# A change to a kernel

A Trainium2 kernel in raw Bass. Each change is traced through the code before it is run; then its result is given, and at the end why.

## The inputs

From the reference program:

~~~python
kernel_name = 'mk_xattn_ffn_d4_seqx_r8_8577d0'
~~~

The reference program's inputs, by name, type and shape:

~~~text
x: float32 [8, 128, 256]
ctx_2048: float32 [8, 128, 256]
mask_Bx1x2048_fk1: float32 [8, 1, 256]
mask_BxS2_ik0: int32 [8, 128]
L0_xattn_Wh: float32 [2, 128, 128]
L0_xattn_wg_w: float32 [256, 256]
L0_xattn_wo_w: float32 [256, 256]
L0_xattn_gn_gamma: float32 [256]
L0_xattn_gn_beta: float32 [256]
L0_ffn_w_fc: float32 [1024, 256]
L0_ffn_w_proj: float32 [256, 1024]
L1_xattn_Wq: float32 [128, 128]
L1_xattn_bq: float32 [128]
L1_xattn_Wk: float32 [128, 128]
L1_xattn_bk: float32 [128]
L1_xattn_Wv: float32 [128, 128]
L1_xattn_bv: float32 [128]
L1_ffn_weight: float32 [256, 256]
L1_ffn_gate_w: float32 [8, 256]
L1_ffn_A_w: float32 [8, 16, 256]
L1_ffn_B_w: float32 [8, 256, 16]
L2_xattn_Wq: float32 [256, 256]
L2_xattn_Wk: float32 [256, 256]
L2_xattn_Wv: float32 [256, 256]
L2_ffn_w_router: float32 [8, 256]
L2_ffn_wg: float32 [8, 640, 256]
L2_ffn_wu: float32 [8, 640, 256]
L2_ffn_wd: float32 [8, 256, 640]
L2_ffn_sg: float32 [2, 640, 256]
L2_ffn_su: float32 [2, 640, 256]
L2_ffn_sd: float32 [2, 256, 640]
L3_xattn_Wq: float32 [256, 256]
L3_xattn_bq: float32 [256]
L3_xattn_Wk: float32 [256, 256]
L3_xattn_bk: float32 [256]
L3_xattn_Wv: float32 [256, 256]
L3_xattn_bv: float32 [256]
L3_xattn_Wo: float32 [256, 256]
L3_xattn_bo: float32 [256]
L3_xattn_ln_gamma: float32 [256]
L3_xattn_ln_beta: float32 [256]
L3_xattn_residual_scale: float32 []
L3_ffn_gate_w: float32 [8, 256]
L3_ffn_w_gate: float32 [8, 256, 176]
L3_ffn_w_up: float32 [8, 256, 176]
L3_ffn_w_down: float32 [8, 176, 256]
L3_ffn_shgate_w: float32 [256]
L3_ffn_shw_gate: float32 [256, 352]
L3_ffn_shw_up: float32 [256, 352]
L3_ffn_shw_down: float32 [352, 256]
~~~

## The kernel

This version passes the check below. Parts that the changes do not touch are left out, as marked.

~~~python
from contextlib import ExitStack
import numpy as np
import concourse.bass as bass
from concourse import mybir
F32 = mybir.dt.float32
BF16 = mybir.dt.bfloat16
I32 = mybir.dt.int32
U32 = mybir.dt.uint32
ALU = mybir.AluOpType
ACT = mybir.ActivationFunctionType
AX = mybir.AxisListType
B, S, D = 8, 128, 256
P = 128
DC = D // P
N = B * S
HALF = N // 2
# ... lines 17 to 28 left out
L2_H, L2_HD = 32, 8
RMS_EPS = 1e-6
# ... lines 31 to 37 left out
        self.engine, self.semaphore, self.count = engine, semaphore, 0
    def mark(self, instruction):
        self.count += 1
        instruction.then_inc(self.semaphore, 1)
    def settle(self):
        self.engine.wait_ge(self.semaphore, self.count)
def over_batches(row, n=B):
    return row.unsqueeze(1).to_broadcast([row.shape[0], n, row.shape[1]])
def over_last(cols, k):
    return cols.unsqueeze(2).to_broadcast([cols.shape[0], cols.shape[1], k])
# ... lines 48 to 61 left out
def rstd_on_pool(nc, pool, T, var_ready, rstd_ready, n=1):
# ... lines 63 to 82 left out
        self.scale = self.SC[:, 8:12]
# ... lines 84 to 108 left out
def l0_attention(nc, T, sem):
# ... lines 110 to 112 left out
    step, half_set, var_ready, rstd_ready, xn_ready = map(sem, ("l0a_step", "l0a_half_set", "l0a_var", "l0a_rstd", "l0a_xn"))
    ctx_turned, xn_turned, ctxT_ready, xnT_ready = map(sem, ("l0a_ctx_turned", "l0a_xn_turned", "l0a_ctxT", "l0a_xnT"))
    k_mm, q_mm, k_ready, q_ready, v_mm, v_ready = map(sem, ("l0a_k_mm", "l0a_q_mm", "l0a_k", "l0a_q", "l0a_v_mm", "l0a_v"))
# ... lines 116 to 118 left out
    X, PS = T.X, T.PS
    F = Fp8(T)
    WV = T.view(20544, 2048)
    MAGIC = T.view(14336, 2048)
    KT = T.view(0, L0_H * N).rearrange("p (h n) -> p h n", h=L0_H)
# ... lines 124 to 130 left out
    with nc.Block() as block:
        @block.sync
        def _(sp):
            for g in range(2):
                sp.dma_start(T.CTX[:, 4 * g:4 * g + 4, :],
                             T.dram["ctx"][4 * g:4 * g + 4].rearrange("b p d -> p b d")).then_inc(ctx_in, 16)
            sp.dma_start(T.Wh[:, :, :], T.dram["Wh"].rearrange("h d e -> d h e")).then_inc(wh_in, 16)
            sp.dma_start(T.wo[:, :, :], T.dram["wo"].rearrange("(c p) n -> p c n", c=DC)).then_inc(wo_in, 16)
            sp.dma_start(T.wfc[:, :, :], T.dram["wfcT"].rearrange("(c p) n -> p c n", c=DC)).then_inc(T.wfc_in, 16)
            sp.dma_start(T.wproj[:, :, :], T.dram["wprojT"].rearrange("(c p) n -> p c n", c=L0_FC)).then_inc(T.wproj_in, 16)
            sp.dma_start(T.slot_rows.rearrange("(t p) d -> p t d", p=P),
                         T.slot_zeros.unsqueeze(1).to_broadcast([P, SLOT_TILES, D])).then_inc(slots_zeroed, 16)
            sp.wait_ge(slots_zeroed, 16)
        @block.scalar
        def _(act):
# ... lines 146 to 173 left out
            for k in range(2 * DC):
                act.wait_ge(wy_turned, k + 1)
                nc.scalar.activation(WYT[:, k // 2, (k % 2) * HALF:(k % 2 + 1) * HALF], PS[:, 4 + k, :],
                                     ACT.Copy).then_inc(wyT_ready, 1)
# ... lines 178 to 183 stand in the diff
            nc.gpsimd.tensor_copy(T.ident16[:, :], T.ident[:, :]).then_inc(half_set, 1)
            pool.wait_ge(half_set, 2)
            rstd_on_pool(nc, pool, T, var_ready, rstd_ready, 2)
# ... lines 187 to 315 left out
def l0_ffn(nc, T, sem):
    step, var_ready, rstd_ready, xn_ready = map(sem, ("l0f_step", "l0f_var", "l0f_rstd", "l0f_xn"))
# ... lines 318 to 320 left out
    inv_ready, v_ready, h8_ready, proj_mm, x_done = map(sem, ("l0f_inv", "l0f_v", "l0f_h8", "l0f_proj_mm", "l0f_x"))
    X, PS = T.X, T.PS
# ... lines 323 to 328 left out
    F = Fp8(T)
# ... lines 330 to 332 left out
        def _(pool):
            rstd_on_pool(nc, pool, T, var_ready, rstd_ready, 1)
# ... lines 335 to 409 left out
PARTS = 3
# ... lines 411 to 415 left out
POS = D
PC = POS // P
GROUPS = 4
V_PITCH = P + L1_HD
def split_rest(nc, steps, whole, first, second, third, done):
    steps.mark(nc.vector.tensor_tensor(whole, whole, first, ALU.subtract))
    steps.settle()
    steps.mark(nc.vector.tensor_copy(second, whole))
    steps.settle()
    nc.vector.tensor_tensor(third, whole, second, ALU.subtract).then_inc(done, 1)
def l1_attention(nc, T, sem):
    step, var_ready, rstd_ready, xn_ready = map(sem, ("l1a_step", "l1a_var", "l1a_rstd", "l1a_xn"))
    w_in, mask_in, mask_turned, mask_ready, const_ready = map(sem, ("l1a_w_in", "l1a_mask_in", "l1a_mask_turned", "l1a_mask", "l1a_const"))
    k_mm, q_mm, v_mm, k_copied, q_copied, v_ready = map(sem, ("l1a_k_mm", "l1a_q_mm", "l1a_v_mm", "l1a_k_copied", "l1a_q_copied", "l1a_v"))
    k_split, q_split = map(sem, ("l1a_k_split", "l1a_q_split"))
    stack_in = [sem(f"l1a_stack_in{n}") for n in range(4)]
    k_written, q_written = sem("l1a_k_written"), [sem(f"l1a_q_written{n}") for n in range(4)]
# ... lines 433 to 439 stand in the diff
    at = [0]
    def take(cols, dt=F32):
        v = T.view(at[0], cols)
        at[0] += cols
        return v if dt == F32 else v.bitcast(dt)
# ... lines 445 to 452 left out
    Q = T.XN[:, :, :].rearrange("p b t -> p (b t)")
    KP = [take(B * POS // 2, BF16) for _ in range(PARTS)]
    QP = [take(B * POS // 2, BF16) for _ in range(PARTS)]
    STACK_COLS = L1_H * POS // 2
# ... lines 457 to 465 stand in the diff
    NEGF = ring[:, 0:B * POS]
    MX = take(B * L1_H * PC).rearrange("p (b k) -> p b k", b=B)
    MT = take(2 * P).rearrange("p (r t) -> p r t", r=2)
# ... lines 469 to 475 stand in the diff
    LEAD = STEPS_B + 4
    LAG = 2
    SCALE = float(L1_HD) ** -0.5
    with nc.Block() as block:
        @block.sync
        def _(sp):
# ... lines 482 to 487 left out
            def write_parts(parts, scratch, b, written):
                for i in range(PARTS):
                    sp.dma_start(scratch[b, i].rearrange("d h t -> h d t"),
                                 parts[i][:, b * POS:(b + 1) * POS]).then_inc(written, 16)
            def load_stacks(b):
# ... lines 493 to 495 left out
                for m in range(PARTS):
                    rows = slice(PARTS * L1_HD * m, PARTS * L1_HD * (m + 1))
# ... lines 498 to 530 left out
        def _(pool):
            rstd_on_pool(nc, pool, T, var_ready, rstd_ready)
            pool.wait_ge(rstd_ready, 1)
# ... lines 534 to 541 stand in the diff
                nc.gpsimd.tensor_tensor(ATT[:, b % 2, :], ATT[:, b % 2, :], MASKB[:, b, :], ALU.mult).then_inc(att_ready, 1)
                pool.wait_ge(att_ready, b + 1)
                nc.gpsimd.tensor_tensor(X[:, b, :], X[:, b, :], ATT[:, b % 2, :], ALU.add).then_inc(x_done, 1)
            pool.wait_ge(x_done, B)
# ... lines 546 to 637 left out
        def _(dve):
# ... lines 639 to 644 left out
            for p in range(4):
                dve.wait_ge(k_copied, 2 * p + 2)
                cols = slice(p * 512, (p + 1) * 512)
                split_rest(nc, steps, K[:, cols], KP[0][:, cols], KP[1][:, cols], KP[2][:, cols], k_split)
            for p in range(4):
                dve.wait_ge(q_copied, 2 * p + 2)
                cols = slice(p * 512, (p + 1) * 512)
# ... lines 652 to 658 stand in the diff
            for n in range(B * PC):
                dve.wait_ge(v_mm, n + 1)
# ... lines 661 to 663 left out
                target = VZ[n][:, :].rearrange("p (g x) -> p g x", x=V_PITCH)[:, :, 0:P].rearrange("p g (j r) -> p g j r", r=32)[:, :, :, 0:L1_HD]
# ... lines 665 to 720 left out
    steps.mark(nc.vector.scalar_tensor_tensor(out=R.scores, in0=R.onehot[:, 0], scalar=-1e30, in1=R.scores,
                                              op0=ALU.mult, op1=ALU.add))
    steps.settle()
    first_max(nc, steps, R.scores, R.top[:, 1, :], R.onehot[:, 1], R.tie, R.priority)
def combine(nc, steps, R, out, scale, done):
# ... lines 726 to 732 left out
    nc.vector.tensor_tensor(out, R.onehot[:, 0], R.onehot[:, 1], ALU.add).then_inc(done, 1)
def softmax_weights(nc, steps, dve, R, exp_ready):
    dve.wait_ge(exp_ready, 1)
    steps.mark(nc.vector.tensor_scalar(R.weight[:, 0, :], R.gap, 1.0, None, ALU.add))
    steps.settle()
    steps.mark(nc.vector.reciprocal(R.weight[:, 0, :], R.weight[:, 0, :]))
# ... lines 739 to 744 stand in the diff
        self.onehot = take(2 * B * EXPERTS).rearrange("p (k b e) -> p k b e", k=2, b=B)
# ... lines 746 to 751 left out
    def __init__(self, T, at=0):
        self.T, self.at = T, at
    def __call__(self, cols, dt=F32):
# ... lines 755 to 758 left out
def turn_xn(nc, pe, T, xn_ready, xn_turned, bank=0):
    for c in range(DC):
        for b in range(B):
            if c == 0:
                pe.wait_ge(xn_ready, b + 1)
            t = nc.tensor.transpose(T.PS[:, bank + 2 * c + b // 4, (b % 4) * P:(b % 4 + 1) * P],
                                    T.XN[:, b, c * P:(c + 1) * P], T.ident[:, :])
            if b % 4 == 3:
                t.then_inc(xn_turned, 1)
def copy_xnT(nc, act, T, xn_turned, xnT_ready, bank=0):
    for k in range(2 * DC):
        act.wait_ge(xn_turned, k + 1)
        nc.scalar.activation(T.XNT[:, k // 2, (k % 2) * HALF:(k % 2 + 1) * HALF], T.PS[:, bank + k, :],
                             ACT.Copy).then_inc(xnT_ready, 1)
def l1_ffn(nc, T, sem):
    step, var_ready, rstd_ready, xn_ready, xn_turned, xnT_ready = map(sem, ("l1f_step", "l1f_var", "l1f_rstd", "l1f_xn", "l1f_xn_turned", "l1f_xnT"))
    w_in, low_mm, gap_ready, exp_ready, cw_ready = map(sem, ("l1f_w_in", "l1f_low_mm", "l1f_gap", "l1f_exp", "l1f_cw"))
    t_ready, t_turned, tT_ready, out_mm, x_done = map(sem, ("l1f_t", "l1f_t_turned", "l1f_tT", "l1f_out_mm", "l1f_x"))
    X, PS = T.X, T.PS
    ER = EXPERTS * RANK
    LOW = ER + EXPERTS
    take = Arena(T)
# ... lines 781 to 789 left out
    with nc.Block() as block:
        @block.sync
        def _(sp):
# ... lines 793 to 798 stand in the diff
        @block.tensor
        def _(pe):
            turn_xn(nc, pe, T, xn_ready, xn_turned)
            pe.wait_ge(w_in, 48)
            pe.wait_ge(xnT_ready, 4)
# ... lines 804 to 822 left out
        def _(act):
            copy_xnT(nc, act, T, xn_turned, xnT_ready)
            act.wait_ge(gap_ready, 1)
            nc.scalar.activation(R.gap, R.gap, ACT.Exp).then_inc(exp_ready, 1)
            for k in range(2):
                act.wait_ge(t_turned, k + 1)
                nc.scalar.activation(TWT[:, k * HALF:(k + 1) * HALF], PS[:, k, :], ACT.Copy).then_inc(tT_ready, 1)
        @block.vector
        def _(dve):
# ... lines 832 to 844 left out
            for b in range(B):
                nc.vector.tensor_tensor(TW[:, b], low(b)[:, 0:ER].rearrange("p (e r) -> p e r", e=EXPERTS),
                                        over_last(CW[:, b, :], RANK), ALU.mult).then_inc(t_ready, 1)
            for k in range(4):
                dve.wait_ge(out_mm, k + 1)
# ... lines 850 to 856 stand in the diff
            if i == 0:
                sp.wait_ge(whole_ready, side * 2 * DC + 2 * c + 2)
            elif i == 1:
                sp.wait_ge(split_done, side * 2 * DC + 2 * c + 2)
            sp.dma_start(scratch[side, :, i, c * P:(c + 1) * P, :].rearrange("b r t -> r b t"),
                         parts[i][:, c, :].rearrange("p (b t) -> p b t", b=B)).then_inc(written, 16)
def load_stacks(sp, scratch, b, k_stack, q_stack, heads, width, paired, loaded):
    k_rows, q_rows = (scratch[side, b].rearrange("i (d h) t -> i d (h t)", h=heads) for side in range(2))
    at = 0
    for i, n in enumerate(paired):
        rows = slice(at, at + n * width)
        sp.dma_start(k_stack[rows].rearrange("p h t -> p (h t)"), k_rows[0:n].rearrange("i d x -> (i d) x")).then_inc(loaded, 16)
        sp.dma_start(q_stack[rows].rearrange("p h t -> p (h t)"),
                     q_rows[i].unsqueeze(0).to_broadcast([n, width, heads * S])).then_inc(loaded, 16)
# ... lines 871 to 1092 stand in the diff
                if b >= 2:
                    dve.wait_ge(att_turned, b - 1)
                steps.mark(nc.vector.reciprocal(REC[:, r, :], PS[:, 4 + r, D:2 * D]))
                steps.settle()
                nc.vector.tensor_tensor(ATT[:, r, :], PS[:, 4 + r, 0:D], REC[:, r, :], ALU.mult).then_inc(att_ready, 1)
            def add(b):
# ... lines 1099 to 1108 left out
        self.n_shared, self.cols, self.sigmoid_router = n_shared, cols, sigmoid_router
        self.before, self.slots_after = before, slots_after
# ... lines 1111 to 1116 left out
    step, var_ready, rstd_ready, xn_ready, xn_turned, xnT_ready = map(s, ("step", "var", "rstd", "xn", "xn_turned", "xnT"))
# ... lines 1118 to 1121 left out
    rows_in, written = [s("rows_in0"), s("rows_in1")], [s("written0"), s("written1")]
# ... lines 1123 to 1125 left out
    X, PS = T.X, T.PS
    chunks, starts, cols, pieces, before = shape.chunks, shape.starts, shape.cols, shape.pieces, shape.before
# ... lines 1128 to 1132 left out
    take = Arena(T)
# ... lines 1134 to 1158 left out
    ROWS = lower[:, 0:2 * D].rearrange("p (r d) -> p r d", r=2)
# ... lines 1160 to 1482 left out
def l3_attention(nc, T, sem):
    step, var_ready, rstd_ready, xn_ready, xn_turned, xnT_ready = map(sem, ("l3a_step", "l3a_var", "l3a_rstd", "l3a_xn", "l3a_xn_turned", "l3a_xnT"))
    w_in, small_in, proj_mm, copied, v_mm, v_ready, split_done = map(sem, ("l3a_w_in", "l3a_small_in", "l3a_proj_mm", "l3a_copied", "l3a_v_mm", "l3a_v", "l3a_split"))
    written = [sem("l3a_k_written"), sem("l3a_q_written")]
    BUFS = 2
    stack_in = [sem(f"l3a_stack_in{n}") for n in range(BUFS)]
    score_mm, clip_ready, exp_ready, pv_mm, att_ready, out_mm, delta_ready, x_done = map(sem, ("l3a_score_mm", "l3a_clip", "l3a_exp", "l3a_pv_mm", "l3a_att", "l3a_out_mm", "l3a_delta", "l3a_x"))
    wk_in, beta_added, stacks_zeroed, padded_zeroed, first_ready = map(sem, ("l3a_wk_in", "l3a_beta", "l3a_stacks_zeroed", "l3a_padded_zeroed", "l3a_first"))
    X, PS = T.X, T.PS
    HH = L3_H // 2
    PITCH = P + L3_HD
    ROWS = sum(L3_PAIRED) * L3_HD
    NG = 2
    SCALE = float(L3_HD) ** -0.5
    LIM = SCORE_LIM / SCALE
    take = Arena(T)
    WQ, WK, WV, WO = (take(DC * D).rearrange("p (c o) -> p c o", c=DC) for _ in range(4))
# ... lines 1500 to 1504 left out
    parts = [[take(DC * N // 2, BF16).rearrange("p (c n) -> p c n", c=DC) for _ in range(PARTS)] for _ in range(2)]
    whole = [take(DC * N).rearrange("p (c n) -> p c n", c=DC) for _ in range(2)]
    stacks = take(2 * BUFS * L3_H * S // 2)
    every = stacks.bitcast(BF16).rearrange("p (s h t) -> p s h t", h=L3_H, t=S)
    STK = [[every[:, side * BUFS + n] for n in range(BUFS)] for side in range(2)]
    padded = take((2 * B + 1) * NG * PITCH)
    VZ = [padded[:, n * NG * PITCH:(n + 1) * NG * PITCH] for n in range(2 * B)]
    OZ = padded[:, 2 * B * NG * PITCH:]
    VT = take(2 * D).rearrange("p (r o) -> p r o", r=2)
    CLIP = take(2 * 8 * S).rearrange("p (s h n) -> p s h n", s=2, h=8)
    SLOTS = 4
    E = take(SLOTS * 8 * S).rearrange("p (s h n) -> p s h n", s=SLOTS, h=8)
    REC = take(2 * D).rearrange("p (r d) -> p r d", r=2)
    CT = take(DC * N).rearrange("p (c n) -> p c n", c=DC)
    DELTA = take(B * D).rearrange("p (b d) -> p b d", b=B)
    LAG = 2
    UNITS = 2
    with nc.Block() as block:
# ... lines 1523 to 1621 left out
            def copies(side):
                for k in range(4):
                    act.wait_ge(proj_mm, 4 * side + k + 1)
                    cols = slice((k % 2) * HALF, (k % 2 + 1) * HALF)
                    for target, done in ((parts[side][0], first_ready), (whole[side], copied)):
                        nc.scalar.activation(target[:, k // 2, cols], PS[:, 4 + k, :], ACT.Identity,
                                             bias=BQK[:, 1 - side, k // 2:k // 2 + 1]).then_inc(done, 1)
# ... lines 1629 to 1638 left out
        def _(dve):
# ... lines 1640 to 1651 left out
            def split(side):
                for k in range(4):
                    dve.wait_ge(copied, 4 * side + k + 1)
                    cols = slice((k % 2) * HALF, (k % 2 + 1) * HALF)
                    split_rest(nc, steps, whole[side][:, k // 2, cols], *(parts[side][i][:, k // 2, cols] for i in range(PARTS)), split_done)
# ... lines 1657 to 1707 left out
            for b in range(B):
                nc.vector.scalar_tensor_tensor(out=X[:, b, :], in0=DELTA[:, b, :], scalar=T.rstd[:, b:b + 1],
                                               in1=X[:, b, :], op0=ALU.mult, op1=ALU.add).then_inc(x_done, 1)
# ... lines 1711 to 1717 stand in the diff
    T.slot_results = T.scratch("slot_results", [SLOT_TILES * P, D], F32)
def more_arrays(a, out):
# ... lines 1720 to 1725 left out
    out["l1f_low"] = np.concatenate([a["L1_ffn_A_w"].reshape(EXPERTS * RANK, D).T, a["L1_ffn_gate_w"].T], axis=1)
    out["l1f_b"] = a["L1_ffn_B_w"].transpose(0, 2, 1).reshape(EXPERTS * RANK, D)
# ... lines 1728 to 1733 stand in the diff
    out["l2f_router"] = a["L2_ffn_w_router"].T
    by_row = np.arange(D).reshape(L3_H, L3_HD).T.reshape(D)
# ... lines 1736 to 1749 left out
    out["full_tiles"] = np.tile(P * np.arange(B, dtype=np.float32), EXPERTS)
    out["tile_numbers"] = np.repeat(np.arange(SLOT_TILES, dtype=np.float32), EXPERTS - 1)
SUBLAYERS = [l0_attention, l0_ffn, l1_attention, l1_ffn, l2_attention, l2_ffn, l3_attention, l3_ffn]
# ... lines 1753 to 1758 stand in the diff
    with ExitStack() as ctx:
        def sb(name, shape, dt=F32):
            return ctx.enter_context(nc.sbuf_tensor(name, shape, dt))
        def sem(name):
            return ctx.enter_context(nc.semaphore(name))
        T.X = sb("X", [P, B, D])
        T.XN = sb("XN", [P, B, D])
        T.XNT = sb("XNT", [P, DC, N])
        T.CTX = sb("CTX", [P, B, D])
        T.CTXT = sb("CTXT", [P, DC, N])
        T.ident = sb("ident", [P, P])
        T.ident16 = sb("ident16", [P, P], BF16)
        T.ones = sb("ones", [P, P])
        T.priority = sb("priority", [P, EXPERTS])
        T.bn = sb("bn", [P, B, 6])
        T.mv = sb("mv", [P, B, 2])
        T.vareps = sb("vareps", [P, B])
        T.rstd = sb("rstd", [P, B])
        T.minus_half = sb("minus_half", [P, 2 * P])
        arena = sb("arena", [P, ARENA])
        T.view = lambda at, n: arena[:, at:at + n]
        at = 24576
        T.Wh, T.DnT, T.wg, T.wo, T.gn, T.wfc, T.wproj = (
            T.view(at + a, n * k).rearrange("p (n k) -> p n k", n=n)
# ... lines 1783 to 1788 stand in the diff
        T.scratch = lambda name, shape, dt: nc.dram_tensor(name, shape, dt, kind="Internal").ap()
# ... lines 1790 to 1793 left out
            def _(sp):
                sp.dma_start(T.priority[:, :], T.dram["priority"].unsqueeze(0).to_broadcast([P, EXPERTS])).then_inc(priority_in, 16)
                sp.wait_ge(priority_in, 16)
            @block.vector
            def _(dve):
                nc.vector.memset(T.ones[:, :], 1.0).then_inc(consts_set, 1)
                nc.vector.memset(T.slot_zeros, 0.0).then_inc(consts_set, 1)
                dve.wait_ge(consts_set, 2)
# ... lines 1802 to 1811 left out
            def _(sp):
                for b in range(0, B, 2):
                    sp.dma_start(out[b:b + 2].rearrange("b p d -> p b d"), T.X[:, b:b + 2, :]).then_inc(stored, 16)
                sp.wait_ge(stored, 16 * (B // 2))
# ... lines 1816 to 1837 left out
    dram = {k: nc.dram_tensor("in_" + k, v.shape, mybir.dt.from_np(v.dtype), kind="ExternalInput").ap()
            for k, v in arrays.items()}
# ... lines 1840 to 1843 left out
~~~

## The check

Each version is built for the chip and then run in the instruction-level simulator with its race detector on. The run must end, and the outputs must be finite and agree with the reference within bounds. A version can fail by a data race, a semaphore race, a deadlock, NaN or inf, wrong values, a read of memory that it has not written, or a refusal by the build. The simulator fills memory that was never written with NaN and refuses most reads of bytes that still belong to an earlier tile.

## Change 1, to the kernel above

~~~diff
--- before.py
+++ after.py
@@ -178,6 +178,7 @@
         @block.gpsimd
         def _(pool):
             nc.gpsimd.memset(T.minus_half[:, :], -0.5).then_inc(half_set, 1)
+            nc.gpsimd.memset(T.padded, 0.0).then_inc(T.padded_zeroed, 1)
             pool.wait_ge(half_set, 1)
             pool.wait_ge(ident_in, 16)
             rstd_on_pool(nc, pool, T, var_ready, rstd_ready, 1)
@@ -433,7 +434,7 @@
     maxrow_in = [sem("l1a_maxrow_in0"), sem("l1a_maxrow_in1")]
     probe_mm, probe_read, maxT_ready = map(sem, ("l1a_probe_mm", "l1a_probe_read", "l1a_maxT"))
     score_mm, exp_ready, pv_mm, att_ready, x_done = map(sem, ("l1a_score_mm", "l1a_exp", "l1a_pv_mm", "l1a_att", "l1a_x"))
-    padded_zeroed, const_copied = sem("l1a_padded_zeroed"), sem("l1a_const_copied")
+    const_copied = sem("l1a_const_copied")
     den_read, maskb_in = sem("l1a_den_read"), sem("l1a_maskb_in")
     X, PS = T.X, T.PS
     BUFS = 4
@@ -457,9 +458,7 @@
     stacks = take(2 * BUFS * STACK_COLS)
     every = stacks.bitcast(BF16).rearrange("p (s h t) -> p s h t", h=L1_H, t=POS)
     KS, QS = ([every[:, side * BUFS + n] for n in range(BUFS)] for side in range(2))
-    padded = take((B * PC + 1) * GROUPS * V_PITCH)
-    VZ = [padded[:, n * GROUPS * V_PITCH:(n + 1) * GROUPS * V_PITCH] for n in range(B * PC)]
-    OZ = padded[:, B * PC * GROUPS * V_PITCH:]
+    VZ, OZ = T.padded_tiles[:B * PC], T.padded_tiles[B * PC]
     VT = take(2 * P).rearrange("p (r o) -> p r o", r=2)
     ring = take(4 * GROUPS * POS)
     E = ring.rearrange("p (s j t) -> p s j t", s=4, j=GROUPS)
@@ -469,7 +468,7 @@
     MTP = take(2 * PARTS * P // 2, BF16).rearrange("p (r i t) -> p r i t", r=2, i=PARTS)
     REC = take(2 * POS).rearrange("p (r t) -> p r t", r=2)
     ATT = take(2 * POS).rearrange("p (r t) -> p r t", r=2)
-    assert at[0] <= ARENA, at[0]
+    assert at[0] <= PADDED_AT, at[0]
     STEPS_B = GROUPS * PC
     MK = L1_H * PC
     RING = L1_H + 1
@@ -534,8 +533,6 @@
             nc.gpsimd.memset(stacks[64:BIAS_ROW, 0:STACK_COLS], 0.0).then_inc(const_ready, 1)
             nc.gpsimd.memset(stacks[BIAS_ROW:P, 0:STACK_COLS], TWO_BF16_ONES).then_inc(const_ready, 1)
             pool.wait_ge(const_ready, 2)
-            nc.gpsimd.memset(padded[:, :], 0.0).then_inc(padded_zeroed, 1)
-            pool.wait_ge(padded_zeroed, 1)
             pool.wait_ge(maskb_in, 16)
             for b in range(B):
                 pool.wait_ge(den_read, 2 * b + 2)
@@ -652,7 +649,7 @@
                 split_rest(nc, steps, Q[:, cols], QP[0][:, cols], QP[1][:, cols], QP[2][:, cols], q_split)
             nc.vector.tensor_scalar(NEGROW[0:1, :], NEGF[0:1, :], 1.0, NEG / SCALE, ALU.subtract, ALU.mult).then_inc(mask_ready, 1)
             dve.wait_ge(mask_ready, 2)
-            dve.wait_ge(padded_zeroed, 1)
+            dve.wait_ge(T.padded_zeroed, 1)
             ones_at = OZ[:, :].rearrange("p (g x) -> p g x", x=V_PITCH)[:, :, 0:P].rearrange("p g (j r) -> p g j r", r=32)
             for g in range(GROUPS):
                 steps.mark(nc.vector.memset(ones_at[:, g, :, 0:L1_HD], 1.0))
@@ -739,6 +736,8 @@
     steps.settle()
     steps.mark(nc.vector.tensor_tensor(R.weight[:, 1, :], R.gap, R.weight[:, 0, :], ALU.mult))
     steps.settle()
+def value_blocks(tile, width):
+    return tile.rearrange("p (g x) -> p g x", x=P + width)[:, :, 0:P].rearrange("p g (j r) -> p g j r", r=32)[:, :, :, 0:width]
 class Routing:
     def __init__(self, take, priority):
         self.scores = take(B * EXPERTS).rearrange("p (b e) -> p b e", b=B)
@@ -793,6 +792,9 @@
             sp.dma_start(LOWT[:, :, :], T.dram["l1f_low"].rearrange("(c p) o -> p c o", c=DC)).then_inc(w_in, 16)
             sp.dma_start(WT[:, :, :], T.dram["l1f_w"].rearrange("(c p) o -> p c o", c=DC)).then_inc(w_in, 16)
             sp.dma_start(BT[:, :], T.dram["l1f_b"]).then_inc(w_in, 16)
+            sp.dma_start(T.l2_wkv, T.dram["l2_wkv"].rearrange("(c p) o -> p c o", c=DC)).then_inc(T.l2_w_in, 16)
+            sp.dma_start(T.l2_wq, T.dram["l2_wq"].rearrange("(c p) o -> p c o", c=DC)).then_inc(T.l2_w_in, 16)
+            sp.dma_start(T.l2_heads, T.dram["l2_heads"]).then_inc(T.l2_w_in, 16)
         @block.gpsimd
         def _(pool):
             rstd_on_pool(nc, pool, T, var_ready, rstd_ready)
@@ -850,7 +852,6 @@
                 nc.vector.tensor_tensor(X[:, 2 * k:2 * k + 2, :], X[:, 2 * k:2 * k + 2, :],
                                         PS[:, 4 + k, :].rearrange("p (b d) -> p b d", b=2), ALU.add).then_inc(x_done, 1)
             dve.wait_ge(x_done, 4)
-L2_PAIRED = (3, 3, 3)
 def write_parts(sp, scratch, side, parts, whole_ready, split_done, written):
     for i in range(PARTS):
         for c in range(DC):
@@ -871,222 +872,228 @@
         at += n * width
 def l2_attention(nc, T, sem):
     step, var_ready, rstd_ready, xn_ready, xn_turned, xnT_ready = map(sem, ("l2a_step", "l2a_var", "l2a_rstd", "l2a_xn", "l2a_xn_turned", "l2a_xnT"))
-    w_in, proj_mm, squared, v_ready, proj_read = map(sem, ("l2a_w_in", "l2a_proj_mm", "l2a_squared", "l2a_v", "l2a_proj_read"))
-    v_mm = sem("l2a_v_mm")
-    wq_in, log_ready, stacks_zeroed, padded_zeroed = map(sem, ("l2a_wq_in", "l2a_log", "l2a_stacks_zeroed", "l2a_padded_zeroed"))
-    ms_ready, rms_ready, qk_ready, qk_turned, whole_ready, split_done = map(sem, ("l2a_ms", "l2a_rms", "l2a_qk", "l2a_turned", "l2a_whole", "l2a_split"))
-    written = [sem("l2a_k_written"), sem("l2a_q_written")]
-    BUFS = 4
-    stack_in = [sem(f"l2a_stack_in{n}") for n in range(BUFS)]
+    k_mm, q_mm, v_mm, k_copied, k_squared, q_squared = map(sem, ("l2a_k_mm", "l2a_q_mm", "l2a_v_mm", "l2a_k_copied", "l2a_k_squared", "l2a_q_squared"))
+    sums, ms_ready, log_ready, root_ready = map(sem, ("l2a_sums", "l2a_ms", "l2a_log", "l2a_root"))
+    krms_ready, k_ready, q_ready, k_turned, q_turned, kT_ready = map(sem, ("l2a_krms", "l2a_k", "l2a_q", "l2a_k_turned", "l2a_q_turned", "l2a_kT"))
+    qz_act, qz_dve, v_ready = map(sem, ("l2a_qz_act", "l2a_qz_dve", "l2a_v"))
     score_mm, exp_ready, pv_mm, att_ready, att_turned, x_done = map(sem, ("l2a_score_mm", "l2a_exp", "l2a_pv_mm", "l2a_att", "l2a_att_turned", "l2a_x"))
     X, PS = T.X, T.PS
-    SLOTS = 4
-    HH = L2_H // 2
-    PITCH = P + L2_HD
-    ROWS = PARTS * PARTS * L2_HD
+    NG = 4
+    SLOTS = 2
+    UNITS = DC
+    SCALE = float(L2_HD) ** -0.5
+    WQ, WKV, HEADS = T.l2_wq, T.l2_wkv, T.l2_heads
     take = Arena(T)
-    WQ = take(DC * D).rearrange("p (c o) -> p c o", c=DC)
-    WKV = take(DC * 2 * D).rearrange("p (c o) -> p c o", c=DC)
-    KQ = take(2 * B * D)
-    KN, QN = (KQ[:, n * B * D:(n + 1) * B * D].rearrange("p (b d) -> p b d", b=B) for n in range(2))
-    SQ = take(2 * D).rearrange("p (r d) -> p r d", r=2)
+    KRAW = take(B * D).rearrange("p (b d) -> p b d", b=B)
+    KN = take(B * D).rearrange("p (b d) -> p b d", b=B)
+    QN = take(B * D).rearrange("p (b d) -> p b d", b=B)
+    SQ = take(2 * B * D).rearrange("p (k b d) -> p k b d", k=2, b=B)
     MS = take(2 * B * L2_H).rearrange("p (k b h) -> p k b h", k=2, b=B)
     RMS = take(2 * B * L2_H).rearrange("p (k b h) -> p k b h", k=2, b=B)
-    parts = [[take(DC * N // 2, BF16).rearrange("p (c n) -> p c n", c=DC) for _ in range(PARTS)] for _ in range(2)]
-    whole = take(DC * N).rearrange("p (c n) -> p c n", c=DC)
-    stacks = take(2 * BUFS * L2_H * S // 2)
-    every = stacks.bitcast(BF16).rearrange("p (s h t) -> p s h t", h=L2_H, t=S)
-    KS, QS = ([every[:, side * BUFS + n] for n in range(BUFS)] for side in range(2))
-    padded = take((2 * B + 1) * 4 * PITCH)
-    VZ = [padded[:, n * 4 * PITCH:(n + 1) * 4 * PITCH] for n in range(2 * B)]
-    OZ = padded[:, 2 * B * 4 * PITCH:]
-    E = KQ.rearrange("p (s h n) -> p s h n", s=SLOTS, h=8)
+    NEWTON = take(B * L2_H).rearrange("p (b h) -> p b h", b=B)
+    KT = take(DC * N).rearrange("p (c n) -> p c n", c=DC)
+    QZ = take(DC * NG * N).rearrange("p (c b g t) -> p c b g t", c=DC, b=B, g=NG)
+    E = take(SLOTS * NG * 512).rearrange("p (s j g n) -> p s j g n", s=SLOTS, j=4, g=NG)
     REC = take(2 * D).rearrange("p (r d) -> p r d", r=2)
-    NEWTON = REC[:, 0, :].rearrange("p (b h) -> p b h", b=B)
     ATT = take(2 * D).rearrange("p (r d) -> p r d", r=2)
-    LAG = 2
-    UNITS = 4
-    SCALE = float(L2_HD) ** -0.5
+    assert take.at <= T.l2_at
+    VZ, OZ = T.padded_tiles[:2 * B], T.padded_tiles[2 * B]
+    def halves(h):
+        return slice(4 * h, 4 * h + 4)
     with nc.Block() as block:
-        @block.sync
-        def _(sp):
-            sp.dma_start(WKV[:, :, :], T.dram["l2_wkv"].rearrange("(c p) o -> p c o", c=DC)).then_inc(w_in, 16)
-            sp.dma_start(WQ[:, :, :], T.dram["l2_wq"].rearrange("(c p) o -> p c o", c=DC)).then_inc(wq_in, 16)
-            for side in range(2):
-                write_parts(sp, T.scr_l2, side, parts[side], whole_ready, split_done, written[side])
-            for side in range(2):
-                sp.wait_ge(written[side], 16 * DC * PARTS)
-            sp.wait_ge(stacks_zeroed, 1)
-            for b in range(B):
-                if b >= BUFS:
-                    sp.wait_ge(score_mm, UNITS * (b - BUFS + 1))
-                load_stacks(sp, T.scr_l2, b, KS[b % BUFS], QS[b % BUFS], L2_H, L2_HD, L2_PAIRED, stack_in[b % BUFS])
         @block.gpsimd
         def _(pool):
             rstd_on_pool(nc, pool, T, var_ready, rstd_ready)
-            pool.wait_ge(rstd_ready, 1)
-            nc.gpsimd.memset(padded[:, :], 0.0).then_inc(padded_zeroed, 1)
-            pool.wait_ge(padded_zeroed, 1)
-            nc.gpsimd.memset(stacks[64:P], 0.0).then_inc(stacks_zeroed, 1)
+            for b in range(B):
+                if b % 4 == 0:
+                    pool.wait_ge(krms_ready, b // 4 + 1)
+                    pool.wait_ge(k_copied, 2 * (b // 4) + 2)
+                nc.gpsimd.tensor_tensor(KN[:, b, :].rearrange("p (h d) -> p h d", h=L2_H), KRAW[:, b, :].rearrange("p (h d) -> p h d", h=L2_H),
+                                        over_last(RMS[:, 0, b, :], L2_HD), ALU.mult).then_inc(k_ready, 1)
         @block.tensor
         def _(pe):
-            pe.wait_ge(w_in, 16)
+            pe.wait_ge(T.l2_w_in, 48)
             for b in range(B):
                 for c in range(DC):
                     t = nc.tensor.matmul(PS[:, b // 2, (b % 2) * D:(b % 2 + 1) * D], T.CTXT[:, c, b * S:(b + 1) * S], WKV[:, c, 0:D],
                                          start=(c == 0), stop=(c == DC - 1))
                 if b % 2:
-                    t.then_inc(proj_mm, 1)
-            turn_xn(nc, pe, T, xn_ready, xn_turned, bank=4)
-            pe.wait_ge(xnT_ready, 4)
-            pe.wait_ge(wq_in, 16)
-            for b in range(B):
+                    t.then_inc(k_mm, 1)
+            for h in range(2):
                 for c in range(DC):
-                    t = nc.tensor.matmul(PS[:, 4 + b // 2, (b % 2) * D:(b % 2 + 1) * D], T.XNT[:, c, b * S:(b + 1) * S], WQ[:, c, :],
-                                         start=(c == 0), stop=(c == DC - 1))
-                if b % 2:
-                    t.then_inc(proj_mm, 1)
-            for side, rows in ((0, KN), (1, QN)):
-                pe.wait_ge(qk_ready, B * (side + 1))
+                    for i in range(4):
+                        if c == 0:
+                            pe.wait_ge(xn_ready, 4 * h + i + 1)
+                        t = nc.tensor.transpose(PS[:, 4 + 2 * h + c, i * P:(i + 1) * P], T.XN[:, 4 * h + i, c * P:(c + 1) * P], T.ident[:, :])
+                    t.then_inc(xn_turned, 1)
+            for h in range(2):
+                pe.wait_ge(xnT_ready, 2 * h + 2)
+                for b in range(4 * h, 4 * h + 4):
+                    for c in range(DC):
+                        t = nc.tensor.matmul(PS[:, 4 + b // 2, (b % 2) * D:(b % 2 + 1) * D], T.XNT[:, c, b * S:(b + 1) * S], WQ[:, c, :],
+                                             start=(c == 0), stop=(c == DC - 1))
+                    if b % 2:
+                        t.then_inc(q_mm, 1)
+            def values(p):
+                if p == 0:
+                    pe.wait_ge(kT_ready, 2 * DC)
+                for b in (2 * p, 2 * p + 1):
+                    for c in range(DC):
+                        t = nc.tensor.matmul(PS[:, p, (b % 2) * D:(b % 2 + 1) * D], T.CTXT[:, c, b * S:(b + 1) * S], WKV[:, c, D:2 * D],
+                                             start=(c == 0), stop=(c == DC - 1))
+                t.then_inc(v_mm, 1)
+            def turn_heads(rows, bank, h, turned):
                 for c in range(DC):
-                    for b in range(B):
-                        t = nc.tensor.transpose(PS[:, 4 * side + 2 * c + b // 4, (b % 4) * P:(b % 4 + 1) * P],
-                                                rows[:, b, c * P:(c + 1) * P], T.ident[:, :])
-                        if b % 4 == 3:
-                            t.then_inc(qk_turned, 1)
-            pe.wait_ge(whole_ready, 4)
-            for b in range(B):
-                for c in range(DC):
-                    t = nc.tensor.matmul(PS[:, b // 2, (b % 2) * D:(b % 2 + 1) * D], T.CTXT[:, c, b * S:(b + 1) * S], WKV[:, c, D:2 * D],
-                                         start=(c == 0), stop=(c == DC - 1))
-                if b % 2:
-                    t.then_inc(v_mm, 1)
+                    for i in range(4):
+                        t = nc.tensor.transpose(PS[:, bank + 2 * h + c, i * P:(i + 1) * P], rows[:, 4 * h + i, c * P:(c + 1) * P], T.ident[:, :])
+                    t.then_inc(turned, 1)
+            for h in range(2):
+                pe.wait_ge(k_ready, 4 * h + 4)
+                pe.wait_ge(k_squared, 4 * h + 4)
+                turn_heads(KN, 0, h, k_turned)
+            values(0)
+            values(1)
+            pe.wait_ge(q_ready, 4)
+            turn_heads(QN, 4, 0, q_turned)
+            values(2)
+            values(3)
+            pe.wait_ge(q_ready, 8)
+            turn_heads(QN, 4, 1, q_turned)
             pe.wait_ge(v_ready, DC * B)
-            pe.wait_ge(whole_ready, 8)
             def scores(n):
-                b, u = n // UNITS, n % UNITS
-                c, g0 = u // 2, 2 * (u % 2)
-                if u == 0:
-                    pe.wait_ge(stack_in[b % BUFS], 16 * 2 * PARTS * (b // BUFS + 1))
-                if n >= 2:
-                    pe.wait_ge(exp_ready, n - 1)
-                for k in range(8):
-                    h = HH * c + 4 * (k % 4) + g0 + k // 4
-                    t = nc.tensor.matmul(PS[:, 2 * (n % 2) + k // 4, (k % 4) * S:(k % 4 + 1) * S],
-                                         KS[b % BUFS][:, h, :], QS[b % BUFS][:, h, :], start=True, stop=True)
+                b, c = n // UNITS, n % UNITS
+                if b % 4 == 0:
+                    pe.wait_ge((qz_act, qz_dve)[c], NG * (b // 4 + 1))
+                if n:
+                    pe.wait_ge(exp_ready, n)
+                for j in range(4):
+                    rows = slice(32 * j, 32 * j + 32)
+                    t = nc.tensor.matmul(PS[:, j, :], KT[rows, c, b * S:(b + 1) * S], QZ[rows, c, b].rearrange("p g t -> p (g t)"),
+                                         start=True, stop=True)
                 t.then_inc(score_mm, 1)
             def weigh(n):
-                b, u = n // UNITS, n % UNITS
-                c, g0 = u // 2, 2 * (u % 2)
+                b, c = n // UNITS, n % UNITS
                 pe.wait_ge(exp_ready, n + 1)
-                if u == 0 and b >= 2:
+                if c == 0 and b >= 2:
                     pe.wait_ge(att_ready, b - 1)
                 for half, tile in ((0, VZ[2 * b + c]), (1, OZ)):
-                    for k in range(8):
-                        g, j = g0 + k // 4, k % 4
-                        t = nc.tensor.matmul(PS[32 * j:32 * j + 32, 4 + b % 2, half * D + c * S:half * D + (c + 1) * S],
-                                             tile[:, g * P + 32 * j:g * P + 32 * j + 32], E[:, n % SLOTS, k, :],
-                                             start=(g == 0 and half == 0),
-                                             stop=(g == 3 and half == 1))
+                    for g in range(NG):
+                        for j in range(4):
+                            t = nc.tensor.matmul(PS[32 * j:32 * j + 32, 4 + b % 2, half * D + c * S:half * D + (c + 1) * S],
+                                                 tile[:, g * P + 32 * j:g * P + 32 * j + 32], E[:, n % SLOTS, j, g, :],
+                                                 start=(g == 0 and half == 0), stop=(g == NG - 1 and half == 1))
                 t.then_inc(pv_mm, 1)
             def turn_back(b):
                 pe.wait_ge(att_ready, b + 1)
                 if b >= 2:
                     pe.wait_ge(x_done, b - 1)
+                else:
+                    pe.wait_ge((qz_act, qz_dve)[b], 2 * NG)
                 for c in range(DC):
                     t = nc.tensor.transpose(PS[:, 6 + b % 2, c * P:(c + 1) * P], ATT[:, b % 2, c * S:(c + 1) * S], T.ident[:, :])
                 t.then_inc(att_turned, 1)
-            for n in range(B * UNITS + LAG):
-                if n < B * UNITS:
-                    scores(n)
-                if n >= LAG:
-                    weigh(n - LAG)
+            for n in range(B * UNITS):
+                scores(n)
+                if n:
+                    weigh(n - 1)
                 if n >= 2 * UNITS and n % UNITS == 0:
                     turn_back(n // UNITS - 2)
+            weigh(B * UNITS - 1)
+            turn_back(B - 2)
             turn_back(B - 1)
         @block.scalar
         def _(act):
-            def inverse_root(side):
-                act.wait_ge(ms_ready, side + 1)
-                nc.scalar.activation(RMS[:, side], MS[:, side], ACT.Ln).then_inc(log_ready, 1)
-                act.wait_ge(log_ready, side + 1)
-                nc.scalar.activation(RMS[:, side], RMS[:, side], ACT.Exp, scale=-0.5).then_inc(rms_ready, 1)
-            def squares(side):
-                for b in range(B):
-                    act.wait_ge(proj_mm, 4 * side + b // 2 + 1)
-                    if side or b >= 2:
-                        act.wait_ge(proj_read, B * side + b - 1)
-                    nc.scalar.activation(SQ[:, b % 2, :], PS[:, 4 * side + b // 2, (b % 2) * D:(b % 2 + 1) * D],
-                                         ACT.Square).then_inc(squared, 1)
-            def copies(side):
-                for k in range(4):
-                    act.wait_ge(qk_turned, 4 * side + k + 1)
-                    if side:
-                        act.wait_ge(split_done, k + 1)
-                    cols = slice((k % 2) * HALF, (k % 2 + 1) * HALF)
-                    nc.scalar.activation(parts[side][0][:, k // 2, cols], PS[:, 4 * side + k, :], ACT.Copy)
-                    nc.scalar.activation(whole[:, k // 2, cols], PS[:, 4 * side + k, :], ACT.Copy).then_inc(whole_ready, 1)
-            squares(0)
-            copy_xnT(nc, act, T, xn_turned, xnT_ready, bank=4)
-            inverse_root(0)
-            squares(1)
-            inverse_root(1)
-            copies(0)
-            copies(1)
+            nc.scalar.preload_act_table_set("natural_log_exp_and_others")
+            def inverse_root(side, part, n):
+                act.wait_ge(ms_ready, n + 1)
+                nc.scalar.activation(RMS[:, side, part], MS[:, side, part], ACT.Ln).then_inc(log_ready, 1)
+                act.wait_ge(log_ready, n + 1)
+                nc.scalar.activation(RMS[:, side, part], RMS[:, side, part], ACT.Exp, scale=-0.5).then_inc(root_ready, 1)
+            for p in range(4):
+                act.wait_ge(k_mm, p + 1)
+                nc.scalar.activation(KRAW[:, 2 * p:2 * p + 2, :], PS[:, p, :].rearrange("p (b d) -> p b d", b=2), ACT.Copy).then_inc(k_copied, 1)
+                for b in (2 * p, 2 * p + 1):
+                    nc.scalar.activation(SQ[:, 0, b, :], PS[:, p, (b % 2) * D:(b % 2 + 1) * D], ACT.Square).then_inc(k_squared, 1)
+            for k in range(2 * DC):
+                act.wait_ge(xn_turned, k + 1)
+                nc.scalar.activation(T.XNT[:, k % 2, (k // 2) * HALF:(k // 2 + 1) * HALF], PS[:, 4 + k, :], ACT.Copy).then_inc(xnT_ready, 1)
+            inverse_root(0, halves(0), 0)
+            inverse_root(0, halves(1), 1)
+            for b in range(B):
+                act.wait_ge(q_mm, b // 2 + 1)
+                nc.scalar.activation(SQ[:, 1, b, :], PS[:, 4 + b // 2, (b % 2) * D:(b % 2 + 1) * D], ACT.Square).then_inc(q_squared, 1)
+            inverse_root(1, halves(0), 2)
+            for h in range(2):
+                for c in range(DC):
+                    act.wait_ge(k_turned, 2 * h + c + 1)
+                    nc.scalar.activation(KT[:, c, h * HALF:(h + 1) * HALF], PS[:, 2 * h + c, :], ACT.Copy).then_inc(kT_ready, 1)
+            inverse_root(1, halves(1), 3)
+            for h in range(2):
+                act.wait_ge(q_turned, 2 * h + 1)
+                for g in range(NG):
+                    nc.scalar.activation(QZ[:, 0, halves(h), g, :], PS[:, 4 + 2 * h, :].rearrange("p (b t) -> p b t", b=4), ACT.Copy,
+                                         scale=HEADS[:, g:g + 1]).then_inc(qz_act, 1)
             for n in range(B * UNITS):
                 act.wait_ge(score_mm, n + 1)
                 if n >= SLOTS:
                     act.wait_ge(pv_mm, n - SLOTS + 1)
-                nc.scalar.activation(E[:, n % SLOTS].rearrange("p (a h) n -> p a (h n)", a=2), PS[:, 2 * (n % 2):2 * (n % 2) + 2, :],
-                                     ACT.Exp, scale=SCALE).then_inc(exp_ready, 1)
+                nc.scalar.activation(E[:, n % SLOTS].rearrange("p j g n -> p j (g n)"), PS[:, 0:4, :], ACT.Exp, scale=SCALE).then_inc(exp_ready, 1)
         @block.vector
         def _(dve):
             steps = Steps(dve, step)
-            ones_at = OZ[:, :].rearrange("p (g x) -> p g x", x=PITCH)[:, :, 0:P].rearrange("p g (j r) -> p g j r", r=32)
-            def mean_squares(side):
-                for b in range(B):
-                    dve.wait_ge(squared, B * side + b + 1)
-                    nc.vector.tensor_reduce(MS[:, side, b, :], SQ[:, b % 2, :].rearrange("p (h d) -> p h d", h=L2_H),
-                                            AX.X, ALU.add).then_inc(proj_read, 1)
-                dve.wait_ge(proj_read, B * (side + 1))
-                nc.vector.tensor_scalar(MS[:, side], MS[:, side], 1.0 / L2_HD, RMS_EPS, ALU.mult, ALU.add).then_inc(ms_ready, 1)
-            def unit_heads(side, target):
-                dve.wait_ge(rms_ready, side + 1)
-                steps.mark(nc.vector.tensor_tensor(NEWTON, RMS[:, side], RMS[:, side], ALU.mult))
-                steps.settle()
-                steps.mark(nc.vector.tensor_tensor(NEWTON, NEWTON, MS[:, side], ALU.mult))
-                steps.settle()
-                steps.mark(nc.vector.tensor_scalar(NEWTON, NEWTON, -0.5, 1.5, ALU.mult, ALU.add))
-                steps.settle()
-                steps.mark(nc.vector.tensor_tensor(RMS[:, side], RMS[:, side], NEWTON, ALU.mult))
-                steps.settle()
-                for b in range(B):
-                    nc.vector.tensor_tensor(target[:, b, :].rearrange("p (d h) -> p h d", h=L2_H),
-                                            PS[:, 4 * side + b // 2, (b % 2) * D:(b % 2 + 1) * D].rearrange("p (h d) -> p h d", h=L2_H),
-                                            over_last(RMS[:, side, b, :], L2_HD), ALU.mult).then_inc(qk_ready, 1)
-            def split(side):
-                for k in range(4):
-                    dve.wait_ge(whole_ready, 4 * side + k + 1)
-                    cols = slice((k % 2) * HALF, (k % 2 + 1) * HALF)
-                    split_rest(nc, steps, whole[:, k // 2, cols], *(parts[side][i][:, k // 2, cols] for i in range(PARTS)), split_done)
+            def mean_squares(side, h, squared):
+                for b in range(4 * h, 4 * h + 4):
+                    dve.wait_ge(squared, b + 1)
+                    nc.vector.tensor_reduce(MS[:, side, b, :], SQ[:, side, b, :].rearrange("p (h d) -> p h d", h=L2_H),
+                                            AX.X, ALU.add).then_inc(sums, 1)
+                dve.wait_ge(sums, B * side + 4 * h + 4)
+                nc.vector.tensor_scalar(MS[:, side, halves(h)], MS[:, side, halves(h)], 1.0 / L2_HD, RMS_EPS, ALU.mult, ALU.add).then_inc(ms_ready, 1)
+            def newton(side, h):
+                dve.wait_ge(root_ready, 2 * side + h + 1)
+                rms, ms, fix = RMS[:, side, halves(h)], MS[:, side, halves(h)], NEWTON[:, halves(h)]
+                steps.mark(nc.vector.tensor_tensor(fix, rms, rms, ALU.mult))
+                steps.settle()
+                steps.mark(nc.vector.tensor_tensor(fix, fix, ms, ALU.mult))
+                steps.settle()
+                steps.mark(nc.vector.tensor_scalar(fix, fix, -0.5, 1.5, ALU.mult, ALU.add))
+                steps.settle()
+                return nc.vector.tensor_tensor(rms, rms, fix, ALU.mult)
+            def unit_queries(h):
+                for b in range(4 * h, 4 * h + 4):
+                    nc.vector.tensor_tensor(QN[:, b, :].rearrange("p (h d) -> p h d", h=L2_H),
+                                            PS[:, 4 + b // 2, (b % 2) * D:(b % 2 + 1) * D].rearrange("p (h d) -> p h d", h=L2_H),
+                                            over_last(RMS[:, 1, b, :], L2_HD), ALU.mult).then_inc(q_ready, 1)
             row_stats(nc, steps, T, lambda b: X[:, b, :], LN_EPS, var_ready)
-            mean_squares(0)
             dve.wait_ge(rstd_ready, 1)
             normalise(nc, T, lambda b: X[:, b, :], lambda b: T.XN[:, b, :], xn_ready)
-            unit_heads(0, KN)
-            mean_squares(1)
-            unit_heads(1, QN)
-            split(0)
-            split(1)
-            dve.wait_ge(padded_zeroed, 1)
-            for g in range(4):
-                steps.mark(nc.vector.memset(ones_at[:, g, :, 0:L2_HD], 1.0))
-            for b in range(B):
-                dve.wait_ge(v_mm, b // 2 + 1)
-                for c in range(DC):
-                    target = VZ[2 * b + c][:, :].rearrange("p (g x) -> p g x", x=PITCH)[:, :, 0:P].rearrange("p g (j r) -> p g j r", r=32)[:, :, :, 0:L2_HD]
-                    nc.vector.tensor_copy(target, PS[:, b // 2, (b % 2) * D + c * P:(b % 2) * D + (c + 1) * P]
-                                          .rearrange("p (j g d) -> p g j d", j=4, g=4)).then_inc(v_ready, 1)
+            mean_squares(0, 0, k_squared)
+            mean_squares(0, 1, k_squared)
+            newton(0, 0).then_inc(krms_ready, 1)
+            newton(0, 1).then_inc(krms_ready, 1)
+            mean_squares(1, 0, q_squared)
+            mean_squares(1, 1, q_squared)
+            for h in range(2):
+                steps.mark(newton(1, h))
+                steps.settle()
+                unit_queries(h)
+            def value_tiles(p):
+                dve.wait_ge(v_mm, p + 1)
+                for b in (2 * p, 2 * p + 1):
+                    for c in range(DC):
+                        nc.vector.tensor_copy(value_blocks(VZ[2 * b + c], L2_HD),
+                                              PS[:, p, (b % 2) * D + c * P:(b % 2) * D + (c + 1) * P]
+                                              .rearrange("p (j g d) -> p g j d", j=4, g=NG)).then_inc(v_ready, 1)
+            def masked(h):
+                dve.wait_ge(q_turned, 2 * h + 2)
+                for g in range(NG):
+                    nc.vector.tensor_scalar(QZ[:, 1, halves(h), g, :], PS[:, 5 + 2 * h, :].rearrange("p (b t) -> p b t", b=4),
+                                            HEADS[:, g:g + 1], None, ALU.mult).then_inc(qz_dve, 1)
+            value_tiles(0)
+            value_tiles(1)
+            masked(0)
+            value_tiles(2)
+            value_tiles(3)
+            masked(1)
             def attended(b):
                 dve.wait_ge(pv_mm, UNITS * (b + 1))
                 r = b % 2
@@ -1711,7 +1718,6 @@
             dve.wait_ge(x_done, B)
 def more_tensors(T, sb, sem):
     T.scr_k = T.scratch("scr_k", [B, PARTS, L1_HD, L1_H, POS], BF16)
-    T.scr_l2 = T.scratch("scr_l2", [2, B, PARTS, D, S], BF16)
     T.scr_l3 = T.scratch("scr_l3", [2, B, PARTS, D, S], BF16)
     T.scr_q = T.scratch("scr_q", [B, PARTS, L1_HD, L1_H, POS], BF16)
     T.slot_rows = T.scratch("slot_rows", [SLOT_TILES * P, D], F32)
@@ -1728,6 +1734,7 @@
     kv = np.concatenate([a["L2_xattn_Wk"], a["L2_xattn_Wv"]], axis=0).T
     out["l2_wkv"] = np.concatenate([kv[:, 0::2], kv[:, 1::2]], axis=1)
     out["l2_wq"] = a["L2_xattn_Wq"].T
+    out["l2_heads"] = np.tile(np.repeat(np.eye(4, dtype=np.float32), L2_HD, axis=0), (4, 1))
     out["l2f_gate_up"] = np.concatenate([np.concatenate([a["L2_ffn_wg"], a["L2_ffn_sg"]]).transpose(0, 2, 1),
                                          np.concatenate([a["L2_ffn_wu"], a["L2_ffn_su"]]).transpose(0, 2, 1)], axis=2)
     out["l2f_down"] = np.concatenate([a["L2_ffn_wd"], a["L2_ffn_sd"]]).transpose(0, 2, 1)
@@ -1753,6 +1760,8 @@
 class Tensors:
     pass
 ARENA = 42160
+PADDED_AT = ARENA - D - 16 - (2 * B + 1) * 4 * (P + L2_HD)
+L2_W_AT = PADDED_AT - 3 * DC * D - 4
 def build(nc, dram, out):
     T = Tensors()
     T.dram = dram
@@ -1783,6 +1792,14 @@
             for a, n, k in ((0, L0_H, L0_HD), (256, L0_H, S), (512, DC, D), (1024, DC, D), (1536, 2, D),
                             (2048, DC, L0_F), (4096, L0_FC, D)))
         T.slot_zeros = T.view(ARENA - D, D)
+        T.padded = T.view(PADDED_AT, (2 * B + 1) * 4 * (P + L2_HD))
+        T.padded_tiles = [T.padded[:, n * 4 * (P + L2_HD):(n + 1) * 4 * (P + L2_HD)] for n in range(2 * B + 1)]
+        T.padded_zeroed = sem("padded_zeroed")
+        T.l2_at = L2_W_AT
+        T.l2_wkv = T.view(L2_W_AT, 2 * DC * D).rearrange("p (c o) -> p c o", c=DC)
+        T.l2_wq = T.view(L2_W_AT + 2 * DC * D, DC * D).rearrange("p (c o) -> p c o", c=DC)
+        T.l2_heads = T.view(L2_W_AT + 3 * DC * D, 4)
+        T.l2_w_in = sem("l2_w_in")
         T.wfc_in = sem("wfc_in")
         T.wproj_in = sem("wproj_in")
         T.PS = ctx.enter_context(nc.psum_tensor("PS", [P, BANKS, 512], F32))
~~~

### Trace

1. The hunks in order.
- L0 attention, Pool: a memset of `T.padded` that increments `T.padded_zeroed`.
- L1 attention: local `padded` and its semaphore go; `VZ, OZ` come from `T.padded_tiles`; the space assert moves to `PADDED_AT`; the Pool memset and wait go; DVE waits on `T.padded_zeroed`.
- `value_blocks` is new. L1 FFN: three loads into `T.l2_wkv`, `T.l2_wq`, `T.l2_heads`, with `T.l2_w_in`. `L2_PAIRED` goes.
- L2 attention is rewritten: masked fp32 queries `QZ` replace the DRAM stacks, over banks 0–7.
- `scr_l2` goes, `l2_heads` arrives, arena constants and views are added.

2. Arena addresses. A padded tile is 4·(128+8) = 544 columns, and 17 make 9248. `PADDED_AT` = 42160−256−16−9248 = 32640, so the region ends at 41888, below `slot_zeros` at 41904. `L2_W_AT` = 32640−1536−4 = 31100. The L0 weights start at 24576, and wproj starts 4096 further on. A 2048-column slot for wfc gives `L0_F` of at most 1024, so wproj ends by 30720. The printed L0 views stay below that. Some L0 views are left out.

3. Does L1 attention fit under 32640? Its 16 heads give `STACK_COLS` 2048. Printed takes: parts 6144, stacks 16384, VT 256, ring 4096, MX 256, MT 256, MTP 384, REC 512, ATT 512, together 28800. That leaves 3840 columns for lines 445–452, which are left out, so the total cannot be formed. The old assert allowed those lines at most 42160−28800−9248 = 4112, so only a use between 3840 and 4112 would trip the new one. Nothing printed shows that.

4. Who zeroes and who sets the ones? Pool's memset is not waited on in L0, but L1's DVE has `dve.wait_ge(T.padded_zeroed, 1)` before writing `ones_at` and the value blocks; PE reads follow the DVE writes. L2 sets no ones and relies on L1's `OZ`. With 4 groups × 4 × 8 rows per 128, `L1_HD` is 8, equal to `L2_HD`, so the pitch and block positions coincide. L2's copies overwrite every L1 value block and leave the zeros between. L3's arena comes later. The sharing holds.

5. The weight loads add 16 each, and PE opens with `pe.wait_ge(T.l2_w_in, 48)`. ACT and DVE read `HEADS` only after `q_turned`, which PE increments after that wait. L2's own takes sum as 6144+4096+1024+256+2048+8192+4096+1024 = 26880, below 31100.

6. K path. k matmuls fill banks 0–3. ACT copies and squares each bank after `k_mm`. Pool for b=0 needs `krms_ready` 1 and `k_copied` 2; for b=4, 2 and 4. All its operands are in SBUF, which Pool requires. `turn_heads(KN, 0, h)` writes banks 0,1 after `k_ready` 4 and `k_squared` 4, then 2,3 after 8. ACT's reads of those banks are over by then, since the Trainium skill's PSUM page calls the ScalarE queue strict FIFO and each square follows its copy. `values(0)` waits `kT_ready` 4, so the KT copies have left banks 0–3.

7. Q path. XN transposes go to bank 4+2h+c; ACT's `k` counts 2h+c, and its indices `k % 2`, `k // 2` agree. q matmuls for h=0 wait `xnT_ready` 2, which frees banks 4,5; h=1 waits 4. `unit_queries` reads banks 4–7 only after `mean_squares(1, 1)` has seen `q_squared` 8, so ACT is not on those banks. `turn_heads(QN, 4, 0)` waits `q_ready` 4; the second waits 8. ACT then reads banks 4 and 6, DVE banks 5 and 7.

8. Could the long prologue lock up? ACT emits `root_ready` in the order 0,1,2,3, and DVE waits 1,2,3,4. The third needs `ms_ready` 3, which needs q squares already issued on ACT. The fourth follows the KT copies, which need `k_turned`, from Pool's K products, from `newton(0, h)`, earlier on DVE. PE's `values(0)` needs only KT. `v_ready` reaches 4 per pair, 16 in all. No cycle.

9. `NEWTON` is rewritten by `newton(1, 0)` after the unsettled last read in `newton(0, 0)`. Between them DVE waits `sums` 12, raised by later DVE operations, and `root_ready` 3. The strict FIFO queue puts the earlier read before those completions. Ordered.

10. Attention loop. scores(0) waits `v_ready` 16 and `qz_act` 4; scores(1) waits `exp_ready` 1 and `qz_dve` 4; n=8 and 9 wait 8. Four matmuls on rows 32j write separate banks j=0–3, so the PSUM page's warning about row tiles in one bank is met. Exp reads all four, and scores(n) waits for exp n. Exp(2) overwrites E slot 0 after `pv_mm` 1; exp(15) waits `pv_mm` 14. Both are met by the preceding loop trip.

11. weigh(0) writes bank 4. ACT's bank-4 reads precede exp(0) in its queue. weigh(2) writes bank 5 after PE passed `qz_dve` 4 in scores(1). In each quadrant the first matmul of c clears the bank's bits; the second half's first write overwrites, and c=0 is already complete when c=1 clears. turn_back(0) and (1) wait for eight `QZ` copies on banks 6 and 7. turn_back runs at n=4,…,14 for b=0–5, then 6 and 7 after weigh(15). At n=5 weigh(4) needs `att_ready` 1, available from pv 2. The tail using `add` is left out, but either attend-then-add or a one-batch lag finds its increments.

12. Values. `HEADS` row 32j+8g+d is one only at g, so `QZ` keeps head g's eight rows, and K's rows in that strip supply its dot product. Tile window `g*P+32j` sees the value block at offset 8g, so output row 32j+8g+d matches the `(j g d)` copy and natural head order. K and Q use unpermuted columns on both sides.

13. Builder questions: `preload_act_table_set`, and `ACT.Copy` with a pointer scale. The ScalarE page allows scale as a `[128,1]` pointer; the Trainium skill does not say whether this builder accepts it for Copy. fp32 row strips start at 0/32/64/96, positions that the TensorE page lists.

14. The traced buffers, banks and counts close. What remains is the partly unseen L1 space sum and the builder's operand checks, neither shown to fail. The riskiest new access is L2's reuse of L1's padded tiles and ones, closed by equal pitch and `dve.wait_ge(T.padded_zeroed, 1)`. The forecast is a pass.

Verdict before the run: it passes the check (chance of passing: 77 in 100).

### Result

The version passed the check. It also gave the right result on a Trainium2 chip.

## Why change 1 passed

A near version failed with a data race:

~~~text
PsumBankConflict: PSUM bank conflict (core 0): Activation READ(PS) and the earlier DVE READ(PS) both use PSUM bank 4, partitions 0-31, and nothing orders them: the earlier instruction is DVE instruction #621 and engine Activation is only synchronized with DVE instructions through #603.
[cut]
~~~

From that version to this one (the hunks that bear on the fault; 3 others are left out):

~~~diff
--- before.py
+++ after.py
@@ -1012,7 +1010,4 @@
                 act.wait_ge(log_ready, n + 1)
                 nc.scalar.activation(RMS[:, side, part], RMS[:, side, part], ACT.Exp, scale=-0.5).then_inc(root_ready, 1)
-            def masked(h, c, g, done):
-                nc.scalar.activation(QZ[:, c, halves(h), g, :], PS[:, 4 + 2 * h + c, :].rearrange("p (b t) -> p b t", b=4), ACT.Copy,
-                                     scale=HEADS[:, g:g + 1]).then_inc(done, 1)
             for p in range(4):
                 act.wait_ge(k_mm, p + 1)
@@ -1035,8 +1030,8 @@
             inverse_root(1, halves(1), 3)
             for h in range(2):
-                for c in range(DC):
-                    act.wait_ge(q_turned, 2 * h + c + 1)
-                    for g in (0, 1):
-                        masked(h, c, g, qz_act)
+                act.wait_ge(q_turned, 2 * h + 1)
+                for g in range(NG):
+                    nc.scalar.activation(QZ[:, 0, halves(h), g, :], PS[:, 4 + 2 * h, :].rearrange("p (b t) -> p b t", b=4), ACT.Copy,
+                                         scale=HEADS[:, g:g + 1]).then_inc(qz_act, 1)
             for n in range(B * UNITS):
                 act.wait_ge(score_mm, n + 1)
@@ -1090,9 +1085,8 @@
                                               .rearrange("p (j g d) -> p g j d", j=4, g=NG)).then_inc(v_ready, 1)
             def masked(h):
-                for c in range(DC):
-                    dve.wait_ge(q_turned, 2 * h + c + 1)
-                    for g in (2, 3):
-                        nc.vector.tensor_scalar(QZ[:, c, halves(h), g, :], PS[:, 4 + 2 * h + c, :].rearrange("p (b t) -> p b t", b=4),
-                                                HEADS[:, g:g + 1], None, ALU.mult).then_inc(qz_dve, 1)
+                dve.wait_ge(q_turned, 2 * h + 2)
+                for g in range(NG):
+                    nc.vector.tensor_scalar(QZ[:, 1, halves(h), g, :], PS[:, 5 + 2 * h, :].rearrange("p (b t) -> p b t", b=4),
+                                            HEADS[:, g:g + 1], None, ALU.mult).then_inc(qz_dve, 1)
             value_tiles(0)
             value_tiles(1)
~~~

The near version broke at the masking of the turned queries. `turn_heads(QN, 4, h, q_turned)` fills banks 4 and 5, then 6 and 7, and both ACT and DVE read them. ACT's loop reads only `PS[:, 4 + 2 * h, :]`, banks 4 and 6; DVE's `masked` reads only `PS[:, 5 + 2 * h, :]`, banks 5 and 7. No wait between the two engines is needed there.

In the near version both engines read `PS[:, 4 + 2 * h + c, :]`: ACT for `for g in (0, 1)`, DVE for `for g in (2, 3)`. Both waited for the same `q_turned` value and nothing ordered one after the other. The message reports an Activation read and DVE instruction #621 reading bank 4, partitions 0-31, with ACT synchronized with DVE only through #603. It does not print the source lines. The pair is likely the h=0, c=0 masking, since the earlier `unit_queries` reads of bank 4 reach ACT through `q_ready` and `q_turned`.

The deciding rule is in the message and the PSUM skill page: two engines on one bank and quadrant collide unless ordered, reads against reads included. The page measured that on trn2; the near version's chip behaviour is not run.

The trace in hindsight. Step 7 decided it: "ACT then reads banks 4 and 6, DVE banks 5 and 7", though it did not state that two reads alone can collide. 

Step 3 rested on left-out L1 takes; the pass shows that the `PADDED_AT` assert held. Step 13's doubts over `preload_act_table_set` and `ACT.Copy` with a pointer scale are settled by the build and the chip result. Step 4 relied on L1 FFN's unprinted arena leaving the padded tiles alone, and step 11 guessed at the tail after `add`; the right result supports both. Step 14 named the shared padded tiles as the riskiest access, while the near failure lay in the query banks.

To carry over. When a change shares PSUM evacuation between ScalarE and VectorE, list the bank each engine reads between the same waits; two unordered reads of one bank and quadrant conflict, so split the work by bank rather than by slices of one bank's use.
